# A change to a kernel

A Trainium2 kernel in raw Bass. Each change is traced through the code before it is run; then its result is given, and at the end why.

## The inputs

From the reference program:

~~~python
kernel_name = 'mk_xattn_ffn_d4_seqx_r8_3bca26'
~~~

The reference program's inputs, by name, type and shape:

~~~text
x: float32 [8, 128, 512]
ctx_4096: float32 [8, 128, 512]
mask_1x1xSxS2_ff0: float32 [1, 1, 128, 128]
L0_xattn_Wq: float32 [512, 512]
L0_xattn_Wk: float32 [512, 128]
L0_xattn_Wv: float32 [512, 128]
L0_xattn_Wo: float32 [512, 512]
L0_ffn_c1_w: float32 [16, 512]
L0_ffn_c2_w: float32 [1792, 16]
L0_ffn_w1: float32 [1792, 512]
L0_ffn_w2t: float32 [1792, 512]
L1_xattn_Wq: float32 [1536, 512]
L1_xattn_Wk: float32 [384, 512]
L1_xattn_Wv: float32 [384, 512]
L1_xattn_Wo: float32 [512, 1536]
L1_ffn_W: float32 [512, 512]
L1_ffn_b: float32 [512]
L1_ffn_lora_A: float32 [512, 16]
L1_ffn_lora_B: float32 [16, 512]
L2_xattn_Wq: float32 [4096, 512]
L2_xattn_Wk: float32 [1024, 512]
L2_xattn_Wv: float32 [1024, 512]
L2_xattn_Wo: float32 [512, 4096]
L2_xattn_q_norm_w: float32 [128]
L2_xattn_k_norm_w: float32 [128]
L2_ffn_weight: float32 [512, 512]
L3_ffn_w1: int32 [5504, 64]
L3_ffn_s1: float32 [11008]
L3_ffn_w2: int32 [5504, 64]
L3_ffn_s2: float32 [11008]
L3_ffn_w3: int32 [5504, 64]
L3_ffn_s3: float32 [11008]
~~~

## The kernel

This version passes the check below. Parts that the changes do not touch are left out, as marked.

~~~python
from contextlib import ExitStack
import concourse.bass as bass
from concourse import mybir
F32, F16, BF16, I32 = mybir.dt.float32, mybir.dt.float16, mybir.dt.bfloat16, mybir.dt.int32
ALU, ACT, AX = mybir.AluOpType, mybir.ActivationFunctionType, mybir.AxisListType
P = 128
B = 8
DIM = 512
KT = DIM // P
EPS = 1e-5
WS = 64.0
class Steps:
    def __init__(self, sem, names):
        self.sem, self.place, self.n = sem, {k: i + 1 for i, k in enumerate(names)}, len(names)
    def count(self, name, turn=0):
        return turn * self.n + self.place[name]
# ... lines 17 to 26 left out
    def filled(self, use):
        return self.filled_sems[self.slot[use]]
# ... lines 29 to 32 left out
    def n_filled(self, use, turn=0):
        return turn * self.per[self.slot[use]] + self.nth[use] + 1
# ... lines 35 to 44 left out
        sb = lambda name, shape, dt: ctx.enter_context(nc.sbuf_tensor(name, shape, dt))
# ... lines 46 to 51 left out
        self.ident = sb("ident", [P, P], F32)
# ... lines 53 to 55 left out
        self.bank = [ctx.enter_context(nc.psum_tensor(f"bank{i}", [P, 512], F32)) for i in range(8)]
        self.in_use = []
    def sem(self, name):
        self.in_use.append(self.nc.alloc_semaphore(name=name))
        return self.in_use[-1]
    def take_stats(self, dve, b):
        at = slice(b, b + 1) if isinstance(b, int) else bass.ds(b, 1)
# ... lines 63 to 68 left out
    def __init__(self, K, name, stack, banks, keep=None, turned=True, stats_taken=True):
        sb = lambda n, shape, dt: stack.enter_context(K.nc.sbuf_tensor(f"{name}_{n}", shape, dt))
        self.K, self.turned, self.uses, self.stats_taken = K, turned, list(range(B)), stats_taken
# ... lines 72 to 80 left out
        K = self.K
# ... lines 82 to 123 left out
        sb = lambda n, shape, dt: stack.enter_context(K.nc.sbuf_tensor(f"f0_{n}", shape, dt))
# ... lines 125 to 141 left out
def first_attention(K, front, x_in, ctx_t, keep_in, wq, wk, wv, wo):
    nc = K.nc
    N, HEADS, KV, D = "a0", 32, 8, 16
    UNITS, GROUPS = 8, 4
    TOTAL = B * UNITS
    VW = D + 1
    by_k, by_q = float(D) ** -0.5 / WS, 1.0 / WS
    NORM, XHI, XLO, CTX = -16, -14, -14, -13
    QPROJ, QSPLIT, KPROJ, KMASK, KSPLIT, VPROJ, VSPLIT = -6, -4, -9, -9, -10, -2, -3
    PHI, PHIA, PLO, MIX = 2, 1, 2, 7
    DIVIDE, OSPLIT, OUT, ADD = 12, 17, 23, 28
    FIRST, END = -16, TOTAL + ADD
# ... lines 154 to 160 left out
    with ExitStack() as c:
        sb = lambda n, shape, dt: c.enter_context(nc.sbuf_tensor(f"{N}_{n}", shape, dt))
        pair = lambda n, shape: (sb(n + "_hi", shape, F16), sb(n + "_lo", shape, F16))
        ring_of = lambda n, k, shape, dt: [sb(f"{n}{i}", shape, dt) for i in range(k)]
        sem = lambda n: K.sem(f"{N}_{n}")
        nat = {"wq": sb("nq", [P, KT, DIM], F32), "wk": sb("nk", [P, KT, P], F32), "wv": sb("nv", [P, KT, P], F32),
               "wo": sb("no", [P, KT, DIM], F32)}
        w_p = {k: pair(k, list(t.shape)) for k, t in nat.items()}
# ... lines 169 to 181 left out
        units, batches, halves = list(range(TOTAL)), list(range(B)), [(b, hf) for b in range(B) for hf in range(2)]
# ... lines 183 to 187 left out
        w_here = {k: [sem(f"{k}_in{i}") for i in range(4 if k == "wq" else 1)] for k in nat}
# ... lines 189 to 203 left out
        const_done, ones_done, keep_here = sem("const"), sem("ones"), sem("keep_in")
# ... lines 205 to 208 left out
        at = lambda t, offset: [(t - offset) // UNITS] if (t - offset) % UNITS == 0 and 0 <= (t - offset) // UNITS < B else []
# ... lines 210 to 232 left out
        with nc.Block() as block:
# ... lines 234 to 383 left out
            def _(act):
# ... lines 385 to 389 left out
                def exponentials(t):
# ... lines 391 to 393 left out
                    for h in range(4):
                        m = act.activation(probs[t % PS][:, h * P:(h + 1) * P], s_bank[t][:, h * P:(h + 1) * P], ACT.Exp,
                                           bias=negmax[t % 4][:, h:h + 1])
# ... lines 397 to 636 left out
class Rotated:
    AHEAD = B - 1
    def __init__(self, K, stack, w, bias_rows, lora_a, lora_b, hadamard):
        sb = lambda n, shape, dt=F32: stack.enter_context(K.nc.sbuf_tensor(f"f1_{n}", shape, dt))
        pair = lambda n, shape: (sb(n + "_hi", shape, F16), sb(n + "_lo", shape, F16))
        self.w, self.bias_rows, self.lora_a, self.lora_b, self.hadamard = w, bias_rows, lora_a, lora_b, hadamard
        self.rank, self.norm = lora_a.shape[0], float(DIM) ** -0.5
        self.nw, self.small, self.had = sb("nw", [P, KT, DIM]), sb("small", [32 + self.rank, DIM]), sb("had", [P, 2, P], F16)
        self.w_p, self.a_p, self.b_p = pair("w", [P, KT, DIM]), pair("a", [self.rank, DIM]), pair("b", [self.rank, DIM])
        self.mv, self.rstd = sb("mv", [P, B, 2]), sb("rstd", [P, B])
        by = 0.01 * WS / self.norm
        self.pieces = {"b": ([t[:, :] for t in self.b_p], self.small[0:self.rank, :], by),
                       "a": ([t[:, :] for t in self.a_p], self.small[32:32 + self.rank, :], 1.0),
                       **{k: ([t[:, k, :] for t in self.w_p], self.nw[:, k, :], WS) for k in range(KT)}}
    def load(self, sp, here):
        sp.dma_start(self.small[0:self.rank, :], self.lora_b).then_inc(here, 16)
# ... lines 653 to 658 stand in the diff
    VW, OT = D + 1, H * D // P
    TOTAL = G * B
    by_q, by_w = float(D) ** -0.5 / WS, 1.0 / WS
    NORM, KV, QUERY = -6, -3, -2
    MIX, DIVIDE, OUT, ADD = 2, 2, 4, 4
# ... lines 664 to 670 stand in the diff
        ring_of = lambda n, k, shape, dt: [sb(f"{n}{i}", shape, dt) for i in range(k)]
        sem = lambda n: K.sem(f"{N}_{n}")
        shapes = {"kv": [P, KT, 2 * D], "wq": [P, KT, H * D], "wo": [P, OT, DIM]}
        nat = {k: sb(f"n_{k}", shape, F32) for k, shape in shapes.items()}
        w_p = {k: [[sb(f"{k}{i}_{n}", shape, F16) for n in ("hi", "lo")] for i in range(2)] for k, shape in shapes.items()}
# ... lines 676 to 684 left out
        batches, all_steps = list(range(B)), list(range(TOTAL))
# ... lines 686 to 699 left out
        per_batch = lambda n: Steps(sem(n), batches)
# ... lines 701 to 703 left out
        xt_in = [sem(f"xt_in{b}") for b in batches]
# ... lines 705 to 711 stand in the diff
        next_in = [sem(f"next_in{i}") for i in range(XB)]
        m_bank = take("m", s_bank.banks + ring.banks[0:1], ks)
        rot_at = lambda t: [rot_pieces[t - SPLIT_ROT]] if 0 <= t - SPLIT_ROT < len(rot_pieces) else []
        row_at = lambda t: [t - ROWS_ROT] if 0 <= t - ROWS_ROT < rot.AHEAD else []
# ... lines 716 to 739 left out
        with nc.Block() as block:
            @block.sync
            def _(sp):
# ... lines 743 to 781 left out
                for t in steps:
# ... lines 783 to 794 left out
                    for use in weights_at(t):
                        kind, g, i = use
                        if use == [u for u in pieces if u[:2] == (kind, g)][-1] and g + 1 < G:
                            sp.wait_ge(wlo_done.sem, wlo_done.count(use))
# ... lines 799 to 804 stand in the diff
                                               xn_hl[b % XB][:, :, :].rearrange("p a n -> p (a n)")).then_inc(next_in[b % XB], 16)
                for b in range(rot.AHEAD - XB, rot.AHEAD):
                    sp.wait_ge(next_in[b % XB], 16 * (b // XB + 1))
            @block.tensor
            def _(pe):
                for banks in (s_bank, o_bank, ring, y_bank):
                    for freed in banks.freed_sems:
                        pe.sem_inc(freed, 1)
# ... lines 813 to 834 left out
                    pe.wait_ge(wlo_done.sem, wlo_done.count(("wq", g, 1)))
# ... lines 836 to 868 left out
                def merge_lora():
                    for use in ((TOTAL - 2, 1), (TOTAL - 1, 0), (TOTAL - 1, 1)):
                        pe.wait_ge(s_bank.freed(use), s_bank.n_drained(use))
                    split(pe, ("kv", TOTAL - 1))
                    split(pe, ("q", TOTAL - 1))
                    pe.wait_ge(rot_lo.sem, rot_lo.count("a"))
# ... lines 875 to 889 stand in the diff
                    for u in live(t):
# ... lines 891 to 897 left out
                    for u in live(t - OUT):
# ... lines 899 to 909 stand in the diff
                    kind, g, i = use
# ... lines 911 to 941 left out
                def exponentials(s, t):
# ... lines 943 to 946 left out
                    for n in range(2):
                        m = act.activation(probs[u % PROBS][:, n, :], s_bank[(s, t)][:, n * KTL * P:(n + 1) * KTL * P], ACT.Exp,
                                           bias=negmax[u % 4][:, n:n + 1])
                    m.then_inc(s_bank.freed((s, t)), 1)
                for t in steps:
# ... lines 952 to 961 left out
                    for use in rot_at(t):
                        if use == rot_pieces[0]:
# ... lines 964 to 973 stand in the diff
                    dst, src = weight(use)
                    dve.wait_ge(whi_done.sem, whi_done.count(use))
                    dve.scalar_tensor_tensor(dst[1], src, WS, dst[0], ALU.mult, ALU.subtract).then_inc(wlo_done.sem, 1)
                def normalise(b):
                    if b >= XB:
                        dve.wait_ge(xlo_done.sem, xlo_done.count(b - XB))
                        dve.wait_ge(xt_in[b - XB], 16)
# ... lines 981 to 1050 left out
                for t in steps:
# ... lines 1052 to 1069 left out
                    for u in live(t - ADD):
                        add_to_x(u)
                    for use in rot_at(t):
                        dst, src, by = rot.pieces[use]
                        dve.wait_ge(rot_hi.sem, rot_hi.count(use))
# ... lines 1075 to 1084 stand in the diff
                def low_of_rows(b):
                    pool.wait_ge(xhi_done.sem, xhi_done.count(b))
                    pool.tensor_tensor(xn_hl[b % XB][:, 1, :], xn[b % XB][:, :], xn_hl[b % XB][:, 0, :],
# ... lines 1088 to 1108 left out
                for t in steps:
# ... lines 1110 to 1117 left out
                    for b in row_at(t):
                        at = slice(b, b + 1)
                        pool.wait_ge(rot_mean, 2 * b + 2)
                        pool.tensor_scalar(rot.rstd[:, at], rot.mv[:, at, 1], EPS, None, ALU.add).then_inc(rot_root, 1)
                        pool.wait_ge(rot_root, 2 * b + 1)
                        pool.tensor_tensor(rot.rstd[:, at], rot.rstd[:, at], K.half[:, 0:1], ALU.pow).then_inc(rot_root, 1)
                    for b in row_at(t - 1):
# ... lines 1125 to 1130 stand in the diff
        self.normed = name == "a2"
# ... lines 1132 to 1145 left out
class Quantised:
    FP8_MAX, MAGIC = 448.0, 1.5 * 2.0 ** 20
    TOP = FP8_MAX + 2.0 ** 8 * MAGIC
    def __init__(self, K, stack, weight, context):
        sb = lambda n, shape, dt=F32: stack.enter_context(K.nc.sbuf_tensor(f"f2_{n}", shape, dt))
# ... lines 1151 to 1154 left out
        self.big, self.whole = sb("big", [P, 2]), sb("whole", [P, 2])
        self.inv, self.scale, self.back, self.out_by = sb("inv", [P, 2]), sb("scale", [P, 2]), sb("back", [P, 2]), sb("out_by", [P, 1])
        self.nw, self.te = K.ctx_hi[:, :, :].bitcast(F32), K.ctx_lo[:, :, :].bitcast(I32)
        self.rows = [t[:, :, :].bitcast(F32).rearrange("p k (b n) -> p (k b) n", n=DIM) for t in (K.xn_hi, K.xn_lo)]
    def load_weight(self, sp, here):
        sp.dma_start(self.nw, self.weight.rearrange("(k p) n -> p k n", p=P)).then_inc(here, 16)
    def load_context(self, sp, here):
# ... lines 1162 to 1173 stand in the diff
    scale = float(D) ** -0.5
    TOTAL = G * B
    HN = H * P
    MIX, OUT, ADD = 3, 4, 5
    END = TOTAL + ADD
    steps = range(A.first, END)
    with ExitStack() as c:
        sb = lambda n, shape, dt: c.enter_context(nc.sbuf_tensor(f"{N}_{n}", shape, dt))
        pair = lambda n, shape: (sb(n + "_hi", shape, F16), sb(n + "_lo", shape, F16))
        twice = lambda f: [f(i) for i in range(2)]
        sem = lambda n: K.sem(f"{N}_{n}")
        nat = {"wq": sb("nq", [P, KT, H * R], F32), "wk": sb("nk", [P, KT, R], F32), "wv": sb("nv", [P, KT, R], F32),
               "wo": sb("no", [R, H, DIM], F32)}
        w_p = {k: twice(lambda i: pair(f"{k}{i}", list(t.shape))) for k, t in nat.items()}
# ... lines 1188 to 1224 left out
        free_banks = iter(K.bank)
# ... lines 1226 to 1229 left out
        LAST = B - 1
# ... lines 1231 to 1238 stand in the diff
        hi_done = Steps(sem("hi"), [u for u in all_made if u[0] == "v" or not A.normed])
# ... lines 1240 to 1290 left out
        with nc.Block() as block:
            @block.sync
            def _(sp):
# ... lines 1294 to 1313 left out
                for s in steps:
# ... lines 1315 to 1337 left out
                            load(kind, g + 1)
# ... lines 1339 to 1347 stand in the diff
                    for freed in banks.freed_sems:
                        pe.sem_inc(freed, 1)
                def split_weight(kind, g):
                    return w_p[kind][g % 2]
# ... lines 1352 to 1528 left out
            def _(dve):
# ... lines 1530 to 1611 left out
                for s in steps:
# ... lines 1613 to 1616 left out
                        dve.wait_ge(col_done, 1)
                    for u in live(s - OUT):
# ... lines 1619 to 1624 stand in the diff
                        mean(use)
# ... lines 1626 to 1686 left out
def ffn(K, L, up_p, down_p, gate_p=None, first_of=None, keep_stats=False):
# ... lines 1688 to 1690 left out
        sb = lambda n, shape, dt: c.enter_context(nc.sbuf_tensor(f"{N}_{n}", shape, dt))
# ... lines 1692 to 1796 left out
def blocks_ffn(K, front):
    nc, N = K.nc, "f0"
    c1, c2, w1, w2 = front.c1, front.c2, front.w1, front.w2
    HID, RANK, BLK, SPAN = w1.shape[1], c1.shape[1], 32, 4
    NT, HALF = HID // P, B // 2
    PARTS, HT, PIECES, TILES = -(-NT // SPAN), HALF * P, NT // 2, 2 * NT
    FIRST, LAG, RING, MASKS = -16, 2, 2, 4
    NORM = {4: 2, 5: 3, 6: 4, 7: 5}
# ... lines 1805 to 1808 left out
    with ExitStack() as c:
        sb = lambda n, shape, dt: c.enter_context(nc.sbuf_tensor(f"{N}_{n}", shape, dt))
        pair = lambda n, shape: (sb(n + "_hi", shape, F16), sb(n + "_lo", shape, F16))
        ring_of = lambda n, k, shape, dt: [sb(f"{n}{i}", shape, dt) for i in range(k)]
        sem = lambda n: K.sem(f"{N}_{n}")
        w_p = {"w1": pair("w1", [P, KT, HID]), "w2": pair("w2", [P, NT, DIM])}
        nat = {"w1": [front.n1] + ring_of("n1", RING - 1, [P, KT, 2 * P], F32), "w2": [front.n2] + ring_of("n2", RING - 1, [P, 2, DIM], F32)}
        c1_p, c2_s, cx_s = front.c1_p, front.c2_s, sb("cx_s", [96, B * P], F16)
        before = sb("before", [P, P], BF16)
# ... lines 1818 to 1823 left out
        tiles, batches = list(range(TILES)), list(range(B))
        live = lambda t: [t] if 0 <= t < TILES else []
        at = lambda table, t: [use for use, when in table.items() if when == t]
# ... lines 1827 to 1835 left out
        mean_done, root_done, const_done, zeroed = sem("mean"), sem("root"), sem("const"), sem("zeroed")
# ... lines 1837 to 2103 left out
        sb = lambda n, shape, dt=F32: stack.enter_context(K.nc.sbuf_tensor(f"a2_{n}", shape, dt))
        self.mv, self.rstd = sb("next_mv", [P, B, 2]), sb("next_rstd", [P, B])
        self.ahead = B - 1
def rotated_ffn(K, rot, nxt):
    nc, N, LAST = K.nc, "f1", B - 1
    XN, XB = 4, 4
    with ExitStack() as c:
# ... lines 2111 to 2124 stand in the diff
        ready = lambda t, late: [t - late] if 0 <= t - late < nxt.ahead else []
        steps = range(0, B + 3)
        with nc.Block() as block:
            @block.sync
            def _(sp):
# ... lines 2130 to 2136 stand in the diff
                    sp.wait_ge(next_lo.sem, next_lo.count(b))
                    sp.wait_ge(y_bank.filled(b), y_bank.n_filled(b))
                    turn(b, xn_hl[b % XB], next_in[b % XB])
                for b in ahead[-XB:]:
                    sp.wait_ge(next_in[b % XB], 16 * (b // XB + 1))
            @block.tensor
            def _(pe):
                for freed in y_bank.freed_sems:
                    pe.sem_inc(freed, 1)
                for b in batches:
                    if b == LAST:
                        pe.wait_ge(last_in, 16)
# ... lines 2149 to 2155 stand in the diff
                act.wait_ge(last_xn_done, 1)
                act.activation(last_hl[:, 0, :], last_xn[:, :], ACT.Copy).then_inc(last_hi_done, 1)
                for t in steps:
                    for b in ready(t, 2):
                        act.wait_ge(next_xn.sem, next_xn.count(b))
                        if b >= XB:
                            act.wait_ge(next_in[b % XB], 16 * (b // XB))
                        act.activation(xn_hl[b % XB][:, 0, :], xn[b % XN][:, :], ACT.Copy).then_inc(next_hi.sem, 1)
            @block.vector
# ... lines 2165 to 2171 stand in the diff
                    dve.wait_ge(y_bank.freed(b), y_bank.n_drained(b))
# ... lines 2173 to 2189 left out
                for t in steps:
# ... lines 2191 to 2193 left out
                    for b in ready(t, 1):
# ... lines 2195 to 2205 stand in the diff
                    pool.tensor_scalar(nxt.rstd[:, at], nxt.mv[:, at, 1], EPS, None, ALU.add).then_inc(next_add.sem, 1)
                    pool.wait_ge(next_add.sem, next_add.count(b))
                    pool.tensor_tensor(nxt.rstd[:, at], nxt.rstd[:, at], K.half[:, 0:1], ALU.pow).then_inc(next_root.sem, 1)
                at = slice(LAST, B)
                pool.wait_ge(mean_done, 1)
# ... lines 2211 to 2224 stand in the diff
                                           ALU.subtract).then_inc(next_lo.sem, 1)
# ... lines 2226 to 2233 stand in the diff
        wq = sb("wq", [P, KT, DIM], BF16)
        tw = [sb(f"tw{i}", [P, DIM], F32) for i in range(3)]
# ... lines 2236 to 2243 stand in the diff
        scaled_done, q_done = Steps(K.sem("f2_scaled"), batches), Steps(K.sem("f2_q"), batches)
        with nc.Block() as block:
            @block.sync
            def _(sp):
                spectra.load(sp)
                packed.load_down(sp, words_here)
# ... lines 2250 to 2252 left out
            def _(pool):
                at = slice(LAST, B)
                pool.wait_ge(row_mean, 1)
                pool.tensor_scalar(Q.rstd[:, at], Q.mv[:, at, 1], EPS, None, ALU.add).then_inc(row_root, 1)
                pool.wait_ge(row_root, 1)
                pool.tensor_tensor(Q.rstd[:, at], Q.rstd[:, at], K.half[:, 0:1], ALU.pow).then_inc(row_root, 1)
                pool.memset(ident16[:, :], 0.0).then_inc(const_done, 1)
# ... lines 2260 to 2268 stand in the diff
                def link(ins):
                    n[0] += 1
                    ins.then_inc(chain, 1)
                    dve.wait_ge(chain, n[0])
                def round_fp8(b):
                    w, e = tw[b % 3], te[b % 2]
                    bits = e[:, :].bitcast(F32)
                    dve.wait_ge(scaled_done.sem, scaled_done.count(b))
                    link(dve.tensor_scalar(e[:, :], w[:, :].bitcast(I32), 0x7F800000, None, ALU.bitwise_and))
                    link(dve.tensor_scalar(bits, bits, 2.0 ** -6, Q.MAGIC, ALU.max, ALU.mult))
                    link(dve.scalar_tensor_tensor(w[:, :], w[:, :], -Q.FP8_MAX, bits, ALU.max, ALU.add))
                    if b >= 2:
                        dve.wait_ge(t_bank.filled(b - 2), t_bank.n_filled(b - 2))
                    dve.scalar_tensor_tensor(xq[b % 2][:, :], w[:, :], Q.TOP, bits, ALU.min, ALU.subtract).then_inc(q_done.sem, 1)
                def add(b):
# ... lines 2284 to 2310 stand in the diff
                add(B - 1)
            @block.tensor
            def _(pe):
# ... lines 2314 to 2321 stand in the diff
                    pe.wait_ge(q_done.sem, q_done.count(b))
                    pe.wait_ge(t_bank.freed(b), t_bank.n_free(b))
                    for k in range(KT):
# ... lines 2325 to 2331 stand in the diff
                    if b == 0:
                        pe.wait_ge(w_rounded, 1)
# ... lines 2334 to 2340 stand in the diff
                def scale(b):
# ... lines 2342 to 2355 stand in the diff
                        act.wait_ge(y_bank.filled(b - 2), y_bank.n_filled(b - 2))
                    act.activation(xq_t[b % 2][:, :, :], t_bank[b][:, :].bitcast(BF16)[:, 0:DIM].rearrange(
# ... lines 2358 to 2364 stand in the diff
class Spectra:
    def __init__(self, K, stack, rows, tables, banks):
        sb = lambda n, shape: stack.enter_context(K.nc.sbuf_tensor(f"x3_{n}", shape, F32))
        self.rows, self.tables = rows, tables
        self.spec, self.inv = sb("spec", [P, 2, P]), sb("inv", [P, 2, P])
# ... lines 2370 to 2388 left out
    def copy(self, act, u):
        b, kind, part = use = self.uses[u]
        dst = self.k_hat[:, b, :] if kind == "k" else self.v_hat[:, b, part, :]
        act.wait_ge(self.ring.filled(use), self.ring.n_filled(use))
        act.activation(dst, self.ring[use][:, :], ACT.Copy).then_inc(self.ring.freed(use), 1)
def lag_attention(K, S, packed):
    nc = K.nc
    import math
    TOP = int(2 * math.log(P))
    assert 8 < TOP <= 16 and TOP - 8 == 1
    GONE = -3.0e38
    spec, inv, pspec, oinv, k_hat, v_hat = S.spec, S.inv, S.pspec, S.oinv, S.k_hat, S.v_hat
    with ExitStack() as c:
        sb = lambda n, shape, dt=F32, cc=c: cc.enter_context(nc.sbuf_tensor(f"x3_{n}", shape, dt))
# ... lines 2403 to 2413 left out
        one = lambda n, i: Banks(K, f"x3_{n}", K.bank[i:i + 1], ["x"])
# ... lines 2415 to 2420 left out
        ROWS = B // 2
        row_stats_done, row_mean_done, row_eps_done, row_root_done = (K.sem(f"x3_row_{n}") for n in ("stats", "mean", "eps", "root"))
        batches = list(range(B))
# ... lines 2424 to 2436 left out
        with nc.Block() as block:
# ... lines 2438 to 2492 left out
            def _(act):
                def normalise(b):
                    act.wait_ge(shift_done, 1)
                    act.activation(K.xn_rows[:, b, :], K.x[:, b, :], ACT.Identity, scale=rstd[:, b:b + 1],
                                   bias=shift[:, b:b + 1]).then_inc(xn_done.sem, 1)
# ... lines 2498 to 2643 left out
                    pool.wait_ge(eps_done.sem, eps_done.count("add", part))
# ... lines 2645 to 2681 left out
        self.LAST = self.HID - (self.NT - 1) * P
# ... lines 2683 to 2685 left out
        self.words = stack.enter_context(K.nc.sbuf_tensor("down_words", [P, self.W2G * self.GROUP], I32))
        self.scales = stack.enter_context(K.nc.sbuf_tensor("down_scales", [P, 2 * self.W2G], F32))
# ... lines 2688 to 2701 left out
class DownWeight:
# ... lines 2703 to 2705 left out
        sb = lambda n, shape, dt: stack.enter_context(K.nc.sbuf_tensor(f"down_{n}", shape, dt))
# ... lines 2707 to 2710 left out
        self.words, self.scales = W.words, W.scales
# ... lines 2712 to 2723 left out
    def at(self, i, later=0):
# ... lines 2725 to 2739 left out
    def turn(self, sp, i):
        W = self.W
# ... lines 2742 to 2766 left out
        at = self.CHUNK // 2 * n
# ... lines 2768 to 2771 left out
        at = 2 * self.W.PER * n
# ... lines 2773 to 2777 left out
        act.activation(self.values(n), self.flat_row(self.ints, n), ACT.Copy, scale=WS).then_inc(self.half_done.sem, 1)
    def scale(self, pool, n):
        g = self.groups(n)
        src = self.values(n).rearrange("p (j c) -> p j c", c=self.W.GROUP)
        dst = self.flat[n % 2][:, 0:g, :, :].rearrange("p j h c -> p (j h) c")
        by = self.scales_of(n).unsqueeze(2).to_broadcast([P, 2 * g, self.W.GROUP])
        pool.wait_ge(self.half_done.sem, self.half_done.count(n))
        if n >= 2:
            pool.wait_ge(self.lo_done.sem, self.lo_done.count(n - 2))
        pool.tensor_tensor(dst, src, by, ALU.mult).then_inc(self.scaled_done.sem, 1)
# ... lines 2788 to 2797 left out
def streamed_packed_ffn(K, W, out):
    nc, N = K.nc, "f3"
    GROUP, NT, LAST, PER = W.GROUP, W.NT, W.LAST, W.PER
    HALF = B // 2
    HT, TILES = HALF * P, 2 * NT
    NORM1, STATS2, NORM2 = -7, 2, 5
    NORM = {b: NORM1 + b // 2 if b < HALF else NORM2 + 2 * (b - HALF) for b in range(B)}
# ... lines 2805 to 2807 left out
    LAG, HB, IB, FB, XN, XB = 2, 3, 4, 6, 4, 4
    FIRST = min(*NORM.values(), *W13.values())
    rows_of = lambda f: P if f < NT - 1 else LAST
    with ExitStack() as c:
        sb = lambda n, shape, dt: c.enter_context(nc.sbuf_tensor(f"{N}_{n}", shape, dt))
        ring_of = lambda n, k, shape, dt: [sb(f"{n}{i}", shape, dt) for i in range(k)]
        sem = lambda n: K.sem(f"{N}_{n}")
        words = {k: sb(f"words_{k}", [P, NT, PER * GROUP], I32) for k in ("w1", "w3")}
        scales = {k: sb(f"scales_{k}", [P, NT, 2 * PER], F32) for k in ("w1", "w3")}
# ... lines 2817 to 2819 left out
        halves = ring_of("halves", FB, [P, 2, DIM], F16)
# ... lines 2821 to 2827 left out
        tiles, batches = list(range(TILES)), list(range(B))
        live = lambda t: [t // 2] if t % 2 == 0 and 0 <= t < 2 * TILES else []
        at = lambda table, t: [use for use, when in table.items() if when == t]
# ... lines 2831 to 2851 left out
        def scale_of(use):
            m, f = use
            return scales[m][:, f, :].unsqueeze(2).to_broadcast([P, 2 * PER, GROUP])
# ... lines 2855 to 3104 left out
        K = Kernel(nc, ctx)
# ... lines 3106 to 3127 left out
        K.xn_rows = rows.enter_context(K.nc.sbuf_tensor("xn_rows", [P, B, DIM], F32))
        quant = Quantised(K, rows, a["L2_ffn_weight"], a["ctx_4096"])
# ... lines 3130 to 3186 left out
~~~

## The check

Each version is built for the chip and then run in the instruction-level simulator with its race detector on. The run must end, and the outputs must be finite and agree with the reference within bounds. A version can fail by a data race, a semaphore race, a deadlock, NaN or inf, wrong values, a read of memory that it has not written, or a refusal by the build. The simulator fills memory that was never written with NaN and refuses most reads of bytes that still belong to an earlier tile.

## Change 1, to the kernel above

~~~diff
--- before.py
+++ after.py
@@ -653,6 +653,13 @@
         sp.dma_start(self.small[32:32 + self.rank, :], self.lora_a).then_inc(here, 16)
         sp.dma_start(self.had[:, :, :], self.hadamard).then_inc(here, 16)
         sp.dma_start(self.nw[:, :, :], self.w.rearrange("(k p) d -> p k d", p=P)).then_inc(here, 16)
+    def bias(self):
+        return self.nw[:, 0, :]
+    def merged(self, k):
+        halves = self.nw[:, 1:KT, :].bitcast(F16).rearrange("p k (a n) -> p (k a) n", a=2)
+        return halves[:, k, :], halves[:, KT + k, :] if k < 2 else self.w_p[1][:, k, :]
+    def load_bias(self, sp, here):
+        sp.dma_start(self.bias(), self.bias_rows).then_inc(here, 16)
 def second_attention(K, rot, wq, wk, wv, wo):
     nc, N = K.nc, "a1"
     G, H, D, KTL, W = 4, 4, 96, 2, 128
@@ -664,7 +671,7 @@
     WKV, WQ, WO, LOADO = -10, -4, -3, -6
     PROBS, PN, PT, QT, KVB, XB = 3, 2, 5, 6, 6, 4
     FIRST, END = min(NORM, WKV, WQ), TOTAL + ADD + 1
-    LOAD_ROT, SPLIT_ROT, ROWS_ROT, MERGE_ROT = 12, 14, TOTAL - B + ADD, TOTAL + 1
+    LOAD_ROT, SPLIT_ROT, ROWS_ROT, MERGE_ROT = 12, 14, TOTAL - B + ADD, TOTAL
     W_AT = {("kv", 0): WKV, ("wq", 0): WQ, ("wq", 1): WQ, **{("wo", i): WO + i for i in range(OT)}}
     with ExitStack() as c:
         sb = lambda n, shape, dt: c.enter_context(nc.sbuf_tensor(f"{N}_{n}", shape, dt))
@@ -705,7 +712,7 @@
         qhi_done, kvhi_done, recip_done, ohi_done, olo_done = (per_step(n) for n in ("qhi", "kvhi", "recip", "ohi", "olo"))
         max_done, phi_done, plo_done = (per_unit(n) for n in ("max", "phi", "plo"))
         q_in, k_in = [sem(f"q_in{i}") for i in range(QT)], [sem(f"k_in{i}") for i in range(QT)]
-        rot_in, rot_mean, rot_root = sem("rot_in"), sem("rot_mean"), sem("rot_root")
+        rot_in, rot_mean, rot_root, bias_in = sem("rot_in"), sem("rot_mean"), sem("rot_root"), sem("bias_in")
         rot_pieces, ks = list(rot.pieces), list(range(KT))
         rot_hi, rot_lo, merged_hi = Steps(sem("rot_hi"), rot_pieces), Steps(sem("rot_lo"), rot_pieces), Steps(sem("merged_hi"), ks)
         next_xn, next_hi, next_lo = (Steps(sem(n), list(range(rot.AHEAD))) for n in ("next_xn", "next_hi", "next_lo"))
@@ -799,6 +806,9 @@
                             load(kind, g + 1)
                     if t == LOAD_ROT:
                         rot.load(sp, rot_in)
+                    if t == SPLIT_ROT + len(rot_pieces):
+                        sp.wait_ge(rot_lo.sem, rot_lo.count(rot_pieces[-1]))
+                        rot.load_bias(sp, bias_in)
                     for b in row_at(t - 1):
                         sp.wait_ge(next_lo.sem, next_lo.count(b))
                         sp.dma_start_transpose(K.xn_pair[:, :, :, b * P:(b + 1) * P].rearrange("p a k n -> p (a k) n"),
@@ -875,15 +885,13 @@
                     for i in ks:
                         pair_matmul(pe, m_bank[i][:, :], tuple(t[:, i * P:(i + 1) * P] for t in rot.a_p),
                                     tuple(t[:, :] for t in rot.b_p), True, False)
-                def merge(k):
-                    pe.wait_ge(rot_lo.sem, rot_lo.count(k))
-                    for i in ks:
-                        sign = bin(i & k).count("1") % 2
-                        for n in range(2):
-                            m = pe.matmul(m_bank[i][:, :], rot.had[:, sign, :], rot.w_p[n][:, k, :], start=False,
-                                          stop=(k == KT - 1 and n == 1))
-                        if k == KT - 1:
-                            m.then_inc(m_bank.filled(i), 1)
+                def merge(i, k):
+                    sign = bin(i & k).count("1") % 2
+                    for n in range(2):
+                        m = pe.matmul(m_bank[i][:, :], rot.had[:, sign, :], rot.w_p[n][:, k, :], start=False,
+                                      stop=(k == KT - 1 and n == 1))
+                    if k == KT - 1:
+                        m.then_inc(m_bank.filled(i), 1)
                 for t in steps:
                     for u in live(t - KV):
                         keys_values(u)
@@ -899,11 +907,14 @@
                         project_out(u)
                     if t == MERGE_ROT:
                         merge_lora()
-                        merge(0)
-                        merge(1)
-                    if t == MERGE_ROT + 1:
-                        merge(2)
-                        merge(3)
+                    if t == MERGE_ROT + 2:
+                        pe.wait_ge(rot_lo.sem, rot_lo.count(ks[-1]))
+                        for i in ks:
+                            merge(i, 0)
+                    if t == MERGE_ROT + 3:
+                        for i in ks:
+                            for k in ks[1:]:
+                                merge(i, k)
             @block.scalar
             def _(act):
                 def high_of_weight(use):
@@ -964,10 +975,10 @@
                             act.wait_ge(rot_in, 64)
                         dst, src, by = rot.pieces[use]
                         act.activation(dst[0], src, ACT.Copy, scale=by).then_inc(rot_hi.sem, 1)
-                    if t == MERGE_ROT + 1:
+                    if t == MERGE_ROT + 4:
                         for k in ks:
-                            act.wait_ge(m_bank.filled(KT - 1), m_bank.n_filled(KT - 1))
-                            act.activation(rot.w_p[0][:, k, :], m_bank[k][:, :], ACT.Copy, scale=rot.norm).then_inc(merged_hi.sem, 1)
+                            act.wait_ge(m_bank.filled(k), m_bank.n_filled(k))
+                            act.activation(rot.merged(k)[0], m_bank[k][:, :], ACT.Copy, scale=rot.norm).then_inc(merged_hi.sem, 1)
             @block.vector
             def _(dve):
                 def low_of_weight(use):
@@ -1075,10 +1086,12 @@
                         dve.scalar_tensor_tensor(dst[1], src, by, dst[0], ALU.mult, ALU.subtract).then_inc(rot_lo.sem, 1)
                     for b in row_at(t - 1):
                         next_row(b)
-                    if t == MERGE_ROT + 1:
+                    if t == MERGE_ROT + 4:
                         for k in ks:
                             dve.wait_ge(merged_hi.sem, merged_hi.count(k))
-                            dve.scalar_tensor_tensor(rot.w_p[1][:, k, :], m_bank[k][:, :], rot.norm, rot.w_p[0][:, k, :],
+                            if k == 2:
+                                dve.wait_ge(m_bank.filled(KT - 1), m_bank.n_filled(KT - 1))
+                            dve.scalar_tensor_tensor(rot.merged(k)[1], m_bank[k][:, :], rot.norm, rot.merged(k)[0],
                                                      ALU.mult, ALU.subtract)
             @block.gpsimd
             def _(pool):
@@ -1125,6 +1138,9 @@
                         pool.wait_ge(next_hi.sem, next_hi.count(b))
                         pool.tensor_tensor(xn_hl[b % XB][:, 1, :], xn[b % XB][:, :], xn_hl[b % XB][:, 0, :],
                                            ALU.subtract).then_inc(next_lo.sem, 1)
+                        if b == 0:
+                            pool.wait_ge(bias_in, 16)
+                        pool.tensor_tensor(K.x[:, b, :], K.x[:, b, :], rot.bias(), ALU.add)
 class Wide:
     def __init__(self, name, groups, dim, key_tiles, turn_at, q_ahead):
         self.name, self.groups, self.dim, self.key_tiles = name, groups, dim, key_tiles
@@ -1162,12 +1178,11 @@
         rows = self.context.rearrange("b s d -> s b d")
         for half in range(2):
             sp.dma_start(self.rows[half], rows[:, 4 * half:4 * half + 4, :]).then_inc(here, 16)
-    def scales(self, dve, wait):
-        at = slice(0, 2)
-        wait(dve.tensor_scalar(self.whole[:, at], self.whole[:, at], 1e-12, None, ALU.max))
+    def scale_of(self, dve, wait, n, largest):
+        at = slice(n, n + 1)
+        wait(dve.tensor_scalar(self.whole[:, at], largest, 1e-12, None, ALU.max))
         wait(dve.reciprocal(self.inv[:, at], self.whole[:, at]))
-        wait(dve.tensor_scalar(self.scale[:, at], self.inv[:, at], self.FP8_MAX, None, ALU.mult))
-        wait(dve.reciprocal(self.back[:, at], self.scale[:, at]))
+        return dve.tensor_scalar(self.scale[:, at], self.inv[:, at], self.FP8_MAX, None, ALU.mult)
 def wide_attention(K, A, wq, wk, wv, wo, mask=None, qw=None, kw=None, quant=None, nxt=None):
     nc, N, G, D, H, KTL = K.nc, A.name, A.groups, A.dim, A.heads, A.key_tiles
     R = D
@@ -1231,8 +1246,8 @@
         last_xn, last_hl = sb("last_xn", [P, DIM], F32), sb("last_hl", [P, 2, DIM], F16)
         last_mean, last_root, last_xn_done, last_hi_done, last_lo_done, last_in = (
             sem(f"last_{n}") for n in ("mean", "root", "xn", "hi", "lo", "in"))
-        LOAD, ROWS = TOTAL - 2, TOTAL - B + ADD
-        quant_in, row_stats, row_mean, row_root, row_xn = (sem(n) for n in ("quant_in", "row_stats", "row_mean", "row_root", "row_xn"))
+        LOAD, LARGEST, ROWS = TOTAL, TOTAL + 2, TOTAL - B + ADD
+        weight_in, quant_in, row_stats, row_mean, row_root, row_xn = (sem(n) for n in ("weight_in", "quant_in", "row_stats", "row_mean", "row_root", "row_xn"))
         w_in = {k: sem(f"{k}_in") for k in nat}
         whi_done = {k: Steps(sem(f"{k}_hi"), [u for u in all_weights if u[0] == k]) for k in nat}
         wlo_done = {k: Steps(sem(f"{k}_lo"), [u for u in all_weights if u[0] == k]) for k in nat}
@@ -1339,9 +1354,9 @@
                     if s == LOAD:
                         for last in (kv_last("k", G - 1), kv_last("v", G - 1), q_last(G - 1)):
                             sp.wait_ge(ring.filled(last), ring.n_filled(last))
-                        quant.load_weight(sp, quant_in)
+                        quant.load_weight(sp, weight_in)
                         quant.load_context(sp, quant_in)
-                sp.wait_ge(quant_in, 48)
+                sp.wait_ge(quant_in, 32)
             @block.tensor
             def _(pe):
                 for banks in (ring, s_bank, o_bank, y_bank):
@@ -1619,6 +1634,9 @@
                         low_of_heads(u)
                     for u in live(s):
                         maxima(u)
+                    if s == LARGEST:
+                        dve.wait_ge(weight_in, 16)
+                        dve.tensor_reduce(quant.big[:, 0:1], quant.nw.rearrange("p k d -> p (k d)"), AX.X, ALU.max, apply_absolute_value=True)
                     for u in live(s - ADD):
                         add_to_x(u)
                     for use in rows_here(s):
@@ -2111,14 +2129,13 @@
         sb = lambda n, shape, dt: c.enter_context(nc.sbuf_tensor(f"{N}_{n}", shape, dt))
         ring_of = lambda n, k, shape, dt: [sb(f"{n}{i}", shape, dt) for i in range(k)]
         sem = lambda n: K.sem(f"{N}_{n}")
-        nbias = sb("nbias", [P, DIM], F32)
         xn, xn_hl = ring_of("xn", XN, [P, DIM], F32), ring_of("xn_hl", XB, [P, 2, DIM], F16)
         last_xn, last_hl = sb("last_xn", [P, DIM], F32), sb("last_hl", [P, 2, DIM], F16)
         batches = list(range(B))
         y_bank = Banks(K, f"{N}_y", K.bank[4:8], batches)
-        bias_in, last_in, next_in = sem("bias_in"), sem("last_in"), [sem(f"next_in{i}") for i in range(XB)]
+        last_in, next_in = sem("last_in"), [sem(f"next_in{i}") for i in range(XB)]
         mean_done, root_done, last_xn_done, last_hi_done, last_lo_done = (sem(n) for n in ("mean", "root", "last_xn", "last_hi", "last_lo"))
-        biased = Steps(sem("biased"), batches)
+        last_biased = sem("last_biased")
         ahead = list(range(nxt.ahead))
         stats_done, next_mean, next_add, next_root = (Steps(sem(n), ahead) for n in ("stats", "next_mean", "next_add", "next_root"))
         next_xn, next_hi, next_lo = (Steps(sem(n), ahead) for n in ("next_xn", "next_hi", "next_lo"))
@@ -2130,7 +2147,6 @@
                 def turn(b, src, here):
                     sp.dma_start_transpose(K.xn_pair[:, :, :, b * P:(b + 1) * P].rearrange("p a k n -> p (a k) n"),
                                            src[:, :, :].rearrange("p a n -> p (a n)")).then_inc(here, 16)
-                sp.dma_start(nbias[:, :], rot.bias_rows).then_inc(bias_in, 16)
                 sp.wait_ge(last_lo_done, 1)
                 turn(LAST, last_hl, last_in)
                 for b in ahead:
@@ -2149,7 +2165,7 @@
                     pe.wait_ge(y_bank.freed(b), y_bank.n_free(b))
                     for k in range(KT):
                         m = pair_matmul(pe, y_bank[b][:, :], tuple(t[:, k, b * P:(b + 1) * P] for t in (K.xn_hi, K.xn_lo)),
-                                        tuple(t[:, k, :] for t in rot.w_p), k == 0, k == KT - 1)
+                                        rot.merged(k), k == 0, k == KT - 1)
                     m.then_inc(y_bank.filled(b), 1)
             @block.scalar
             def _(act):
@@ -2165,7 +2181,8 @@
             def _(dve):
                 def add_to_x(b):
                     x = K.x[:, b, :]
-                    dve.wait_ge(biased.sem, biased.count(b))
+                    if b == LAST:
+                        dve.wait_ge(last_biased, 1)
                     dve.wait_ge(y_bank.filled(b), y_bank.n_filled(b))
                     dve.scalar_tensor_tensor(x, y_bank[b][:, :], 1.0 / WS, x, ALU.mult, ALU.add).then_inc(y_bank.freed(b), 1)
                 def take_stats(b):
@@ -2195,11 +2212,6 @@
                         normalise(b)
             @block.gpsimd
             def _(pool):
-                def add_bias(b):
-                    x = K.x[:, b, :]
-                    if b == LAST:
-                        pool.wait_ge(last_xn_done, 1)
-                    pool.tensor_tensor(x, x, nbias[:, :], ALU.add).then_inc(biased.sem, 1)
                 def root(b):
                     at = slice(b, b + 1)
                     pool.wait_ge(next_mean.sem, next_mean.count(b))
@@ -2211,14 +2223,11 @@
                 pool.tensor_scalar(rot.rstd[:, at], rot.mv[:, at, 1], EPS, None, ALU.add).then_inc(root_done, 1)
                 pool.wait_ge(root_done, 1)
                 pool.tensor_tensor(rot.rstd[:, at], rot.rstd[:, at], K.half[:, 0:1], ALU.pow).then_inc(root_done, 1)
-                pool.wait_ge(bias_in, 16)
-                add_bias(0)
-                add_bias(1)
+                pool.wait_ge(last_xn_done, 1)
+                pool.tensor_tensor(K.x[:, LAST, :], K.x[:, LAST, :], rot.bias(), ALU.add).then_inc(last_biased, 1)
                 for t in steps:
                     for b in ready(t, 0):
                         root(b)
-                    if t + 2 < B:
-                        add_bias(t + 2)
                     for b in ready(t, 2):
                         pool.wait_ge(next_hi.sem, next_hi.count(b))
                         pool.tensor_tensor(xn_hl[b % XB][:, 1, :], xn[b % XN][:, :], xn_hl[b % XB][:, 0, :],
@@ -2226,8 +2235,8 @@
 def quantised_ffn(K, Q, spectra, packed):
     nc, LAST = K.nc, B - 1
     xn = K.xn_rows
-    EARLY = 6
-    LATER = {i: list(range(EARLY + 3 * i, EARLY + 3 * i + 3)) if i < 2 else list(range(EARLY + 2 + 2 * i, EARLY + 4 + 2 * i)) for i in range(B)}
+    EARLY, FIRST = 12, 6
+    LATER = {i: list(range(EARLY + 2 * i, EARLY + 2 * i + 2)) if i < 4 else [EARLY + 4 + i] for i in range(B)}
     assert [u for i in range(B) for u in LATER[i]] == list(range(EARLY, len(spectra.uses)))
     with ExitStack() as c:
         sb = lambda n, shape, dt: c.enter_context(nc.sbuf_tensor(f"f2_{n}", shape, dt))
@@ -2236,8 +2245,11 @@
         te = [sb(f"te{i}", [P, DIM], I32) for i in range(2)]
         xq = [sb(f"xq{i}", [P, DIM], BF16) for i in range(2)]
         xq_t, ident16 = [sb(f"xq_t{i}", [P, KT, P], BF16) for i in range(2)], sb("ident16", [P, P], BF16)
-        row_mean, row_root, whole_done, const_done = (K.sem(f"f2_{n}") for n in ("row_mean", "row_root", "whole", "const"))
-        largest_done, scale_done, chain, words_here = (K.sem(f"f2_{n}") for n in ("largest", "scale", "chain", "words"))
+        row_mean, row_root, const_done = (K.sem(f"f2_{n}") for n in ("row_mean", "row_root", "const"))
+        largest_done, chain, words_here = (K.sem(f"f2_{n}") for n in ("largest", "chain", "words"))
+        one, along = sb("one", [1, 2], F32), sb("along", [1, 2, P], F32)
+        in_row, in_column, along_done, scale_done = ([K.sem(f"f2_{n}{i}") for i in range(2)] for n in ("in_row", "in_column", "along", "scale"))
+        spread = K.bank[2:4]
         w_scaled, w_rounded = K.sem("f2_w_scaled"), K.sem("f2_w_rounded")
         batches = list(range(B))
         t_bank, y_bank = Banks(K, "f2_t", K.bank[0:2], batches), Banks(K, "f2_y", K.bank[2:4], batches)
@@ -2260,9 +2272,6 @@
                 pool.wait_ge(const_done, 1)
                 pool.affine_select(out=ident16[:, :], in_=ident16[:, :], compare_op=ALU.not_equal, fill=1.0,
                                    base=0, pattern=[[-1, P]], channel_multiplier=1).then_inc(const_done, 1)
-                pool.wait_ge(const_done, 2)
-                pool.wait_ge(largest_done, 1)
-                pool.partition_all_reduce(Q.whole[:, :], Q.big[:, :], P, bass.bass_isa.ReduceOp.max).then_inc(whole_done, 1)
             @block.vector
             def _(dve):
                 n = [0]
@@ -2284,27 +2293,35 @@
                     dve.wait_ge(y_bank.filled(b), y_bank.n_filled(b))
                     x = K.x[:, b, :]
                     dve.scalar_tensor_tensor(x, y_bank[b][:, :], Q.out_by[:, 0:1], x, ALU.mult, ALU.add).then_inc(y_bank.freed(b), 1)
-                def round_weight():
-                    bits = Q.te.bitcast(F32)
-                    dve.wait_ge(w_scaled, KT)
-                    link(dve.tensor_scalar(Q.te, Q.nw.bitcast(I32), 0x7F800000, None, ALU.bitwise_and))
-                    link(dve.tensor_scalar(bits, bits, 2.0 ** -6, Q.MAGIC, ALU.max, ALU.mult))
-                    link(dve.scalar_tensor_tensor(Q.nw, Q.nw, -Q.FP8_MAX, bits, ALU.max, ALU.add))
-                    dve.scalar_tensor_tensor(wq[:, :, :], Q.nw, Q.TOP, bits, ALU.min, ALU.subtract).then_inc(w_rounded, 1)
+                def widen(i):
+                    dve.wait_ge(in_row[i], 1)
+                    link(dve.tensor_reduce(one[:, i:i + 1], spread[i][0:1, 0:P], AX.X, ALU.max))
+                    dve.tensor_copy(along[:, i, :], one[:, i:i + 1].to_broadcast([1, P])).then_inc(along_done[i], 1)
+                def scale(i):
+                    dve.wait_ge(in_column[i], 1)
+                    Q.scale_of(dve, link, i, spread[i][:, P:P + 1]).then_inc(scale_done[i], 1)
                 dve.bn_aggr(Q.mv[:, LAST, :], K.stats[:, LAST, :]).then_inc(row_mean, 1)
-                link(dve.tensor_reduce(Q.big[:, 0:1], Q.nw.rearrange("p k d -> p (k d)"), AX.X, ALU.max, apply_absolute_value=True))
+                widen(0)
+                scale(0)
                 dve.wait_ge(row_root, 2)
                 link(dve.tensor_scalar(xn[:, LAST, :], K.x[:, LAST, :], Q.mv[:, LAST, 0:1], Q.rstd[:, LAST:B], ALU.subtract, ALU.mult))
                 link(dve.tensor_reduce(Q.row_max[:, LAST:B], xn[:, LAST, :], AX.X, ALU.max, apply_absolute_value=True))
                 dve.tensor_reduce(Q.big[:, 1:2], Q.row_max[:, :], AX.X, ALU.max).then_inc(largest_done, 1)
-                dve.wait_ge(whole_done, 1)
-                Q.scales(dve, link)
-                dve.sem_inc(scale_done, 1)
+                widen(1)
+                scale(1)
+                bits = Q.te.bitcast(F32)
+                dve.wait_ge(w_scaled, KT)
+                link(dve.tensor_scalar(Q.te, Q.nw.bitcast(I32), 0x7F800000, None, ALU.bitwise_and))
+                link(dve.tensor_scalar(bits, bits, 2.0 ** -6, Q.MAGIC, ALU.max, ALU.mult))
+                round_fp8(0)
+                link(dve.scalar_tensor_tensor(Q.nw, Q.nw, -Q.FP8_MAX, bits, ALU.max, ALU.add))
+                dve.scalar_tensor_tensor(wq[:, :, :], Q.nw, Q.TOP, bits, ALU.min, ALU.subtract).then_inc(w_rounded, 1)
+                dve.wait_ge(scale_done[1], 1)
+                link(dve.reciprocal(Q.back[:, :], Q.scale[:, :]))
                 link(dve.tensor_tensor(Q.out_by[:, :], Q.back[:, 0:1], Q.back[:, 1:2], ALU.mult))
                 for b in batches:
-                    round_fp8(b)
-                    if b == 0:
-                        round_weight()
+                    if b:
+                        round_fp8(b)
                     if b >= 2:
                         add(b - 2)
                 add(B - 2)
@@ -2314,8 +2331,15 @@
                 for banks in (t_bank, y_bank):
                     for freed in banks.freed_sems:
                         pe.sem_inc(freed, 1)
+                pe.transpose(spread[0][0:1, 0:P], Q.big[:, 0:1], K.ident[:, :]).then_inc(in_row[0], 1)
+                pe.wait_ge(along_done[0], 1)
+                pe.transpose(spread[0][:, P:P + 1], along[:, 0, :], K.ident[0:1, 0:1]).then_inc(in_column[0], 1)
+                pe.wait_ge(largest_done, 1)
+                pe.transpose(spread[1][0:1, 0:P], Q.big[:, 1:2], K.ident[:, :]).then_inc(in_row[1], 1)
+                pe.wait_ge(along_done[1], 1)
+                pe.transpose(spread[1][:, P:P + 1], along[:, 1, :], K.ident[0:1, 0:1]).then_inc(in_column[1], 1)
                 spectra.begin(pe)
-                for u in range(EARLY):
+                for u in range(FIRST):
                     spectra.multiply(pe, u)
                 pe.wait_ge(const_done, 2)
                 for b in batches:
@@ -2325,7 +2349,7 @@
                         m = pe.transpose(t_bank[b][:, :].bitcast(BF16)[:, k * P:(k + 1) * P], xq[b % 2][:, k * P:(k + 1) * P],
                                          ident16[:, :])
                     m.then_inc(t_bank.filled(b), 1)
-                    for u in LATER[b][0:1]:
+                    for u in LATER[b][0:1] if b else range(FIRST, EARLY):
                         spectra.multiply(pe, u)
                     pe.wait_ge(t_bank.freed(b), t_bank.n_drained(b))
                     pe.wait_ge(y_bank.freed(b), y_bank.n_free(b))
@@ -2334,7 +2358,7 @@
                     for k in range(KT):
                         m = pe.matmul(y_bank[b][:, :], xq_t[b % 2][:, k, :], wq[:, k, :], start=(k == 0), stop=(k == KT - 1))
                     m.then_inc(y_bank.filled(b), 1)
-                    for u in LATER[b][1:]:
+                    for u in LATER[b][1:] if b else LATER[0]:
                         spectra.multiply(pe, u)
             @block.scalar
             def _(act):
@@ -2342,14 +2366,14 @@
                     if b >= 3:
                         act.wait_ge(q_done.sem, q_done.count(b - 3))
                     act.activation(tw[b % 3][:, :], xn[:, b, :], ACT.Copy, scale=Q.scale[:, 1:2]).then_inc(scaled_done.sem, 1)
-                for u in range(EARLY):
-                    spectra.copy(act, u)
-                act.wait_ge(scale_done, 1)
+                act.wait_ge(scale_done[0], 1)
+                for k in range(KT):
+                    act.activation(Q.nw[:, k, :], Q.nw[:, k, :], ACT.Copy, scale=Q.scale[:, 0:1]).then_inc(w_scaled, 1)
+                act.wait_ge(scale_done[1], 1)
                 for b in range(2):
                     scale(b)
-                    if b == 0:
-                        for k in range(KT):
-                            act.activation(Q.nw[:, k, :], Q.nw[:, k, :], ACT.Copy, scale=Q.scale[:, 0:1]).then_inc(w_scaled, 1)
+                for u in range(FIRST):
+                    spectra.copy(act, u)
                 for b in batches:
                     act.wait_ge(t_bank.filled(b), t_bank.n_filled(b))
                     if b >= 2:
@@ -2358,7 +2382,7 @@
                         "p (k t) -> p k t", k=KT), ACT.Copy).then_inc(t_bank.freed(b), 1)
                     if b + 2 < B:
                         scale(b + 2)
-                    for u in LATER[b]:
+                    for u in (LATER[b] if b else range(FIRST, EARLY + 2)):
                         spectra.copy(act, u)
 FREQ = P // 2 + 1
 PAD = 2 * P - 1
~~~

### Trace

1. Hunks in order.
   - `Rotated` gains `bias()` = `nw[:,0,:]`, `merged(k)` over `nw[:,1:KT,:]` as F16, and `load_bias`.
   - a1: `MERGE_ROT` goes from `TOTAL+1` to `TOTAL`. New semaphore `bias_in`, and SP loads the bias at `t == SPLIT_ROT + len(rot_pieces)`.
   - PE merges per (i, k) at `MERGE_ROT+2` and `+3`. ACT and DVE drain `m_bank` at `+4`, into `merged(k)`. Pool adds the bias to `K.x[:, b, :]`.
   - `scales` becomes `scale_of`, one column at a time.
   - a2: `LOAD = TOTAL`, `LARGEST = TOTAL+2`, new `weight_in`; DVE reduces the weight maximum there. SP's end wait falls from 48 to 32.
   - f1: `nbias`, `bias_in` and `biased` go; `last_biased` comes. PE reads `rot.merged(k)`.
   - f2: `EARLY` 12, `FIRST` 6, new `LATER`. `partition_all_reduce` is replaced by PE transposes into `spread` (banks 2, 3) plus DVE reduces. The ACT, DVE and PE orders change.

2. `merged(k)` layout. `nw[:,1:4,:]` as F16 is [P,3,1024], rearranged to six halves of 512. Halves 0,1 lie in `nw[:,1]`, 2,3 in `nw[:,2]`, 4,5 in `nw[:,3]`. Hi uses halves 0..3 and lo uses 4,5 for k=0,1; k=2,3 use `w_p[1]`. The conditional binds only to the second tuple element. Nothing touches `nw[:,0]`, which holds the bias.

3. Is `nw` still being read when the bias lands? `rot_pieces` is b, a, 0, 1, 2, 3, so pieces run at t=14..19 and the load is at t=20. `sp.wait_ge(rot_lo.sem, rot_lo.count(rot_pieces[-1]))` waits for 6. DVE's low for piece 3 waits `rot_hi`, so both readers have finished. SP at step 20 waits on DVE step 19, which needs ACT step 19; no later SP step is seen to feed those. `bias_rows` fitted the [P, DIM] `nbias` and fits `bias()`.

4. Merge steps: TOTAL=32, END=37, last step 36. `merge_lora` is at 32, merges at 34 and 35, drains at 36 = `MERGE_ROT+4`, so inside the range. Could the earlier `merge_lora` seize banks in use? It waits for the last three `s_bank` uses, up to (31,1), and the last "kv" and "q" splits. Scores for u=31 are issued at t=31 by `live(t)`, so the wait looks satisfiable. The bodies of mix and `project_out` are left out; nothing printed shows them using these banks.

5. Accumulation: each of four banks starts with the LoRA product, `True, False`. `merge(i, 0)` and then k=1..3 follow with `start=False`, and `filled(i)` is incremented on k=3, n=1. All four k contribute once per bank, with the same signs as before. One wait for `rot_lo.count(3)` covers all pieces.

6. Drain overlap. ACT may read bank 0 while PE writes bank 1: different banks. ACT's target halves are old weights, whose readers ended before PE's `rot_lo` wait, which precedes `filled`. DVE k=0,1 write `nw[:,3]`, which PE does not read. At k=2 it overwrites `w_p[1][:,2,:]`, which PE reads for every i; `dve.wait_ge(m_bank.filled(KT - 1), ...)` stands before it, and the Trainium skill's tensor engine page says matmuls complete in program order. DVE reads bank k only after `merged_hi.count(k)`.

7. Pool's early bias add. Does it overtake DVE's read of x for `next_row(b)`? The chain is `next_xn`, then DVE's `next_hi`, then Pool's `wait_ge(next_hi...)`. The last add into x[b] is at t=28+b and the row at 29+b, so x is final. b=0..6 get the bias once here. `bias_in` reaches 16 from one DMA, waited before b=0.

8. f1: row 7 gets its bias after `last_xn_done`, and `add_to_x(LAST)` waits `last_biased`. Removing `biased` for b<7 leaves the order to the separate blocks. Pool reaches `last_xn_done` after both `root_done` increments, which DVE's normalisation needs; no cycle. `rot.merged(k)` is read under the same name as it was written.

9. a2: TOTAL+2 lies below END=TOTAL+5. SP waits for the last k, v and q projections before overwriting `ctx_hi` and `xn_*`. DVE waits `weight_in` 16 before its reduce. The two context DMAs make `quant_in` 32, so the reduced end wait is exact. The load comes two SP steps before the DVE wait; no cycle is visible.

10. f2 reduction shapes. `big[:,0:1]` [128,1] gives [1,128] in bank 2; DVE reduces to `one` [1,1], broadcasts to `along` [1,128], and PE turns that with a 1x1 identity to [128,1] in column P. All F32, output in PSUM. `big[:,0:1]` was written in a2, and `big[:,1:2]` is covered by `largest_done`.
   - PE's second write into bank 2 waits `along_done[0]`, after the linked DVE read; DVE reads column P after `in_column[0]`. Bank 3 repeats this.
   - y_bank shares these banks: PE's first `y_bank` matmul waits `w_rounded`, which DVE issues after both linked `scale_of` reads.

11. Could `Q.back` read a stale scale column 0? DVE waits only `scale_done[1]` itself, but ACT waited `scale_done[0]` before its four `w_scaled` increments, and DVE waits `w_scaled` KT first. Column 0 is covered. The `bits` inside `round_fp8` is local, so the outer one survives.

12. Removed waits: `whole_done` and the old `scale_done` go with the Pool reduction. Pool still raises `const_done` to 2. ACT scales the weight after `scale_done[0]` and rows after `scale_done[1]`.

13. `LATER`: i=0..3 give 12..19, i=4..7 give 20..23; 24 uses, as the old table had, so the assertion holds. PE does 0..5, then 6..11 after the transposes of batch 0, then 12, 13 after its matmul. ACT copies 0..5, serves `t_bank[0]`, then copies 6..13. When PE needs a bank freed by copy 6 or 7, ACT has only `filled(0)` to wait for, already incremented. Copies 12, 13 need PE past `w_rounded`, which needs only ACT's earlier `scale(0)` and weight scaling. PE's reduction transposes precede `spectra.begin`, so ACT's late copies do not block them. Later batches copy in the order multiplied.

14. Space: `along` adds 1 KiB and `one` 8 bytes per partition in f2; f1 loses 2 KiB. The whole total cannot be formed. Semaphores grow by six in f2, against the 256 on the core, of which some are reserved.

15. Weighing: no fault was found. The riskiest new access is DVE's write into `w_p[1][:,2,:]` beside PE's merges, closed by the wait for `m_bank.filled(KT - 1)` at k=2. Remaining doubt lies in unseen bank use around the earlier `merge_lora` and in the one-row transposes. The forecast is that it passes.

Verdict before the run: it passes the check (chance of passing: 82 in 100).

### Result

The version passed the check. It also gave the right result on a Trainium2 chip.

## Why change 1 passed

A near version failed with a data race:

~~~text
RaceCondition: Single-core race (core 0)
WRITE(f1_w_hi) without proper synchronization with prior op READ(f1_w_hi) which is PE instruction #6051, but this WRITE is only synchronized with PE instructions through #6044.
Prior Instruction I-10166 :  PE Matmult out=[dt.float32@bank5_set:[[512, 128], [1, 512]]] in=[dt.float16@f1_w_hi_set+512:[[2048, 128], [1, 512]], dt.float16@f1_had_set+128:[[256, 128], [1, 128]]] start_tensor_calc=False stop_tensor_calc=False tile_size=(128, 128) tile_position=(0, 0) 
[cut]
~~~

From that version to this one:

~~~diff
--- before.py
+++ after.py
@@ -656,4 +656,7 @@
     def bias(self):
         return self.nw[:, 0, :]
+    def merged(self, k):
+        halves = self.nw[:, 1:KT, :].bitcast(F16).rearrange("p k (a n) -> p (k a) n", a=2)
+        return halves[:, k, :], halves[:, KT + k, :] if k < 2 else self.w_p[1][:, k, :]
     def load_bias(self, sp, here):
         sp.dma_start(self.bias(), self.bias_rows).then_inc(here, 16)
@@ -976,5 +979,5 @@
                         for k in ks:
                             act.wait_ge(m_bank.filled(k), m_bank.n_filled(k))
-                            act.activation(rot.w_p[0][:, k, :], m_bank[k][:, :], ACT.Copy, scale=rot.norm).then_inc(merged_hi.sem, 1)
+                            act.activation(rot.merged(k)[0], m_bank[k][:, :], ACT.Copy, scale=rot.norm).then_inc(merged_hi.sem, 1)
             @block.vector
             def _(dve):
@@ -1087,5 +1090,7 @@
                         for k in ks:
                             dve.wait_ge(merged_hi.sem, merged_hi.count(k))
-                            dve.scalar_tensor_tensor(rot.w_p[1][:, k, :], m_bank[k][:, :], rot.norm, rot.w_p[0][:, k, :],
+                            if k == 2:
+                                dve.wait_ge(m_bank.filled(KT - 1), m_bank.n_filled(KT - 1))
+                            dve.scalar_tensor_tensor(rot.merged(k)[1], m_bank[k][:, :], rot.norm, rot.merged(k)[0],
                                                      ALU.mult, ALU.subtract)
             @block.gpsimd
@@ -2161,5 +2166,5 @@
                     for k in range(KT):
                         m = pair_matmul(pe, y_bank[b][:, :], tuple(t[:, k, b * P:(b + 1) * P] for t in (K.xn_hi, K.xn_lo)),
-                                        tuple(t[:, k, :] for t in rot.w_p), k == 0, k == KT - 1)
+                                        rot.merged(k), k == 0, k == KT - 1)
                     m.then_inc(y_bank.filled(b), 1)
             @block.scalar
~~~

The tightest place is the drain of the merged weight. PE now finishes bank i completely, k=1..3, before bank i+1, and ACT drains bank k as soon as `m_bank.filled(k)` arrives. At that moment PE still has matmuls for later banks to run, and each of them reads `rot.w_p[n][:, k, :]` for k=1..3.

The near version wrote ACT's result to `rot.w_p[0][:, k, :]`. Its message names that: a write of `f1_w_hi` not ordered with PE's read of `f1_w_hi_set+512`, which is k=1, in a matmul to `bank5_set`. The write is synchronized with PE only through #6044, while the read is #6051. The message does not print the writing instruction; it is likely ACT's copy for k=1, let through by bank 1's `filled`.

Here ACT writes `rot.merged(k)[0]`, halves 0 to 3 of `nw[:, 1:KT, :]`. Its last readers, the splits, end before `rot_lo.count(ks[-1])`, which PE waits for before any merge. DVE's low halves for k=0,1 go to halves 4 and 5. Only k=2,3 return to `w_p[1]`, and `dve.wait_ge(m_bank.filled(KT - 1), ...)` at k=2 puts them after PE's last matmul. The f1 matmuls read `rot.merged(k)`, the same places.

The trace in hindsight. The forecast was right. Steps 2 and 6 decided it: the layout of the six halves, and the `filled(KT - 1)` wait before `w_p[1]` is reused.

Step 14's count holds: "Semaphores grow by six in f2". Before, f2 had `row_mean, row_root, whole_done, const_done` and `largest_done, scale_done, chain, words_here`, eight; now six single names and four pairs make fourteen, so the growth is six.

The bodies around the earlier `merge_lora` (step 4) and the projection order in step 9 rested partly on left-out lines. The result settles both of step 15's doubts, bank use and the one-row transposes, for the simulator, and the chip run gave the right result.

To carry over. When a drain is moved from waiting for the last accumulation bank to waiting for each bank, check whether its destination is still an operand of the matmuls for the later banks, and find the wait or separate buffer for every half written.
